# A change to a kernel

A Trainium2 kernel in raw Bass. Each change is traced through the code before it is run; then its result is given, and at the end why.

## The inputs

From the reference program:

~~~python
kernel_name = 'mk_perceiver_d1_seqx_r4_c587e0'
~~~

The reference program's inputs, by name, type and shape:

~~~text
x: float32 [4, 256, 256]
ctx_1024: float32 [4, 4096, 256]
L0_xattn_w_sim: float32 [768]
L0_xattn_b_sim: float32 [1]
L0_xattn_W_qv: float32 [1024, 256]
L0_xattn_b_qv: float32 [256]
L0_attn_Wq: float32 [256, 1024]
L0_attn_Wkv: float32 [256, 2048]
L0_attn_Wo: float32 [1024, 256]
L0_attn_bo: float32 [256]
L0_attn_rel_emb: float32 [32, 16]
L0_ffn_proj_w: float32 [8, 256]
L0_ffn_proj_b: float32 [8]
L0_ffn_expert_bias: float32 [8]
L0_ffn_fc1_w: float32 [8, 512, 256]
L0_ffn_fc1_b: float32 [8, 512]
L0_ffn_fc2_w: float32 [8, 256, 512]
L0_ffn_fc2_b: float32 [8, 256]
L0_ffn_sh1_w: float32 [1024, 256]
L0_ffn_sh1_b: float32 [1024]
L0_ffn_sh2_w: float32 [256, 1024]
L0_ffn_sh2_b: float32 [256]
~~~

## The kernel

This version passes the check below. Parts that the changes do not touch are left out, as marked.

~~~python
from contextlib import ExitStack
import numpy as np
import concourse.bass as bass
from concourse import mybir
F32 = mybir.dt.float32
R32 = mybir.dt.float32r
U32 = mybir.dt.uint32
ALU = mybir.AluOpType
ACT = mybir.ActivationFunctionType
AX = mybir.AxisListType
RMAX = bass.bass_isa.ReduceOp.max
RADD = bass.bass_isa.ReduceOp.add
P = 128
B, N, D = 4, 256, 256
TOK = B * N
TT = TOK // P
# ... lines 17 to 28 left out
BUCKETS, SPAN = 32, 512
E, EH, SH = 8, 512, 1024
CAP = -(-TOK * 2 * 5 // (E * 4))
GW = 2 * N - P
def wait_at(eng, sem, base, per, const, least=0):
    if isinstance(base, int):
        if base * per + const > 0:
            eng.wait_ge(sem, base * per + const)
    else:
        assert least * per + const > 0
        eng.wait_ge(sem, base * per + const)
def carry(eng, passed):
    eng.sem_inc(passed, 1)
class Mem:
    def __init__(self, nc, ctx, stage):
        self.nc, self.ctx, self.stage, self.sems = nc, ctx, stage, []
    def sb(self, name, shape, dt=F32):
        return self.ctx.enter_context(self.nc.sbuf_tensor(f"{self.stage}_{name}", shape, dt))
    def psum(self, name, shape, dt=F32):
        return self.ctx.enter_context(self.nc.psum_tensor(f"{self.stage}_{name}", shape, dt))
    def sem(self, name):
        self.sems.append(self.nc.alloc_semaphore(f"{self.stage}_{name}"))
        return self.sems[-1]
# ... lines 52 to 55 left out
def stage_norm1(nc, g, dram):
    with ExitStack() as ctx:
# ... lines 58 to 66 left out
        oh_in, rel_in, table_done = m.sem("oh_in"), m.sem("rel_in"), m.sem("table_done")
        x_in = [m.sem(f"x_in{i}") for i in range(2)]
        ident_ok, half_ok, stats_ok, mv_ok, var_ok = (m.sem(n) for n in ("ident_ok", "half_ok", "stats_ok", "mv_ok", "var_ok"))
        rstd_ok, e_ok, turned, eT_ok = (m.sem(n) for n in ("rstd_ok", "e_ok", "turned", "eT_ok"))
        with nc.Block() as block:
            @block.sync
            def _(sp):
# ... lines 74 to 86 left out
            def _(pool):
# ... lines 88 to 101 left out
            def _(dve):
# ... lines 103 to 110 left out
                dve.tensor_scalar(var[:, :], mv[:, :, 1], EPS, None, ALU.add).then_inc(var_ok, 1)
                dve.wait_ge(rstd_ok, 1)
                for t in range(TT):
                    dve.tensor_scalar(g.e[:, t, :], g.x[:, t, :], mv[:, t, 0:1], rstd[:, t:t + 1],
                                      ALU.subtract, ALU.mult).then_inc(e_ok, 1)
            @block.tensor
            def _(pe):
# ... lines 118 to 129 left out
            def _(act):
                act.wait_ge(table_done, 1)
                act.mul(g.table[:, :], pB[0:H, :], DH ** 0.5).then_inc(g.table_ok, 1)
# ... lines 133 to 140 left out
def stage_cross(nc, g, dram):
    with ExitStack() as ctx:
# ... lines 143 to 162 left out
        s = {n: m.sem(n) for n in names}
# ... lines 164 to 175 left out
        with nc.Block() as block:
            @block.sync
            def _(sp):
# ... lines 179 to 188 left out
                sp.dma_start(dram["bias_table"].rearrange("q h (r c) -> (q h) r c", c=SPAN),
                             g.table[:, :].unsqueeze(1).broadcast_to([H, P, SPAN])).then_inc(g.table_out, 16)
                sp.wait_ge(g.table_out, 16)
            @block.tensor
            def _(pe):
# ... lines 194 to 233 left out
            def _(act):
# ... lines 235 to 278 left out
            def _(pool):
# ... lines 280 to 302 left out
            def _(dve):
                def make_q(b, nxt):
                    if nxt:
                        wait_at(dve, s["ql_ok"], b, 1, nxt)
                    for kt in range(KT):
                        ins = dve.tensor_scalar(q_raw[:, kt, :], g.eT[:, b + nxt, kt, :], g.wcol[:, kt, 2:3],
                                                g.wcol[:, kt, 1:2], ALU.mult, ALU.add)
# ... lines 310 to 314 left out
                def join(b, part_no):
                    def link(ins, step):
                        ins.then_inc(s["join"], 1)
                        wait_at(dve, s["join"], b, JOIN, step)
                    cols = bass.ds(b * (IT * CS), IT * CS)
                    if part_no == -2:
                        top = g.rowmax[:, bass.ds(b * IT, IT)]
                        mx = maxes[:, cols].rearrange("p (t c) -> p t c", c=CS)
                        link(dve.tensor_reduce(top, mx, AX.X, ALU.max), 1)
                        dve.tensor_tensor(below[:, :, :], mx, top.unsqueeze(2).broadcast_to([P, IT, CS]),
                                          ALU.subtract).then_inc(s["below_ok"], 1)
                    elif part_no == -1:
                        wait_at(dve, s["w8_ok"], b, 1, 1)
                        link(dve.tensor_tensor(wl[:, :, :], w8[:, :, :],
                                               sums[:, cols].rearrange("p (t c) -> p t c", c=CS), ALU.mult), 2)
                        link(dve.tensor_reduce(total[:, :], wl[:, :, :], AX.X, ALU.add), 3)
                        link(dve.reciprocal(rtotal[:, :], total[:, :]), 4)
                        link(dve.tensor_tensor(wn[:, :, :], w8[:, :, :],
                                               rtotal[:, :].unsqueeze(2).broadcast_to([P, IT, CS]), ALU.mult), 5)
                    else:
                        c = part_no
                        for it in range(IT):
                            acc = g.hq[:, b * IT + it, :]
                            if c == 0:
                                ins = dve.tensor_scalar(acc, part[:, it, c, :], wn[:, it, c:c + 1], None, ALU.mult)
                            else:
                                ins = dve.scalar_tensor_tensor(out=acc, in0=part[:, it, c, :], scalar=wn[:, it, c:c + 1],
                                                               in1=acc, op0=ALU.mult, op1=ALU.add)
                        link(ins, 6 + c)
                JOIN = 5 + CS
                def slot(b, k, last_batch):
# ... lines 346 to 359 left out
                    if k >= 2 and k % 2 == 0 and not (last_batch and k - 2 >= SLOTS):
# ... lines 361 to 364 left out
                        dve.reduce_max(maxes[:, bass.ds(col, 1)], pS[:, it, :], AX.X).then_inc(s["maxed"], 1)
                        wait_at(dve, s["maxed"], b, SLOTS // 2, n + 1)
                        dve.tensor_scalar(negmax[:, bass.ds(col, 1)], maxes[:, bass.ds(col, 1)], -1.0, None,
                                          ALU.mult).then_inc(s["neg_ok"], 1)
# ... lines 369 to 380 left out
                for t in range(TT):
                    dve.tensor_tensor_reduce(junk[:, t % 2, :], g.e[:, t, :], g.w1row[:, :], 1.0, 0.0, ALU.mult, ALU.add,
# ... lines 383 to 387 left out
def stage_mix(nc, g, dram):
    with ExitStack() as ctx:
# ... lines 390 to 411 left out
        s = {n: m.sem(n) for n in names}
        with nc.Block() as block:
            @block.sync
            def _(sp):
                sp.dma_start(bq[:, :], dram["b_qv"][None, :].broadcast_to([P, D])).then_inc(s["bq_in"], 16)
            @block.gpsimd
            def _(pool):
# ... lines 419 to 424 left out
                pool.tensor_tensor(g.x[:, :, :], g.x[:, :, :], bq[:, :].unsqueeze(1).broadcast_to([P, TT, D]),
                                   ALU.add).then_inc(s["x_ok"], 1)
# ... lines 427 to 440 left out
            def _(pe):
# ... lines 442 to 493 left out
            def _(act):
# ... lines 495 to 513 left out
            def _(dve):
                steps = [0]
                def link(ins):
                    steps[0] += 1
                    ins.then_inc(s["chain"], 1)
                    dve.wait_ge(s["chain"], steps[0])
                dve.scalar_tensor_tensor(out=rm[:, :], in0=g.rowmax[:, :], scalar=g.bsim[:, 0:1], in1=g.ew1[:, :],
                                         op0=ALU.add, op1=ALU.add).then_inc(s["rm_ok"], 1)
# ... lines 522 to 524 left out
                link(dve.tensor_reduce(bmax[:, :], pairs(rmall), AX.X, ALU.max))
                dve.tensor_tensor(pairs(below), pairs(rm), over(bmax), ALU.subtract).then_inc(s["below_ok"], 1)
                dve.wait_ge(s["wxall_ok"], 1)
                link(dve.tensor_reduce(bsum[:, :], pairs(wxall), AX.X, ALU.add))
                link(dve.reciprocal(brec[:, :], bsum[:, :]))
                dve.tensor_tensor(pairs(wnorm), pairs(wx), over(brec), ALU.mult).then_inc(s["wnorm_ok"], 1)
# ... lines 531 to 533 left out
                def hq_parts(b):
# ... lines 535 to 537 left out
                    dve.tensor_tensor(eh_raw[:, b, :, :], pN[:, b, :, :], g.eT[:, b, :, :], ALU.mult).then_inc(s["eh_raw_ok"], 1)
# ... lines 539 to 542 left out
                def weights(b):
                    for kt in range(KT):
                        ins = dve.scalar_tensor_tensor(out=w14_raw[:, b, kt, :], in0=g.wqv[:, 3 * KT + kt, :],
                                                       scalar=hcT[:, kt, b:b + 1], in1=g.wqv[:, kt, :],
                                                       op0=ALU.mult, op1=ALU.add)
                    ins.then_inc(s["w14_raw_ok"], 1)
                def normalise(b):
                    for it in range(IT):
                        dve.wait_ge(s["mixed"], b * IT + it + 1)
                        tile = g.x[:, b * IT + it, :]
                        dve.tensor_tensor(tile, tile, pX[it][:, 0:D], ALU.add).then_inc(s["x1_ok"], 1)
# ... lines 554 to 561 left out
                    dve.tensor_scalar(var[:, b * IT:(b + 1) * IT], mv[:, b * IT:(b + 1) * IT, 1], EPS, None,
                                      ALU.add).then_inc(s["var_ok"], 1)
                    dve.wait_ge(s["rstd_ok"], b + 1)
                    for t in tiles:
                        dve.tensor_scalar(n2[:, t, :], g.x[:, t, :], mv[:, t, 0:1], rstd[:, t:t + 1],
                                          ALU.subtract, ALU.mult).then_inc(s["n2_ok"], 1)
# ... lines 568 to 592 left out
def stage_values(nc, g, dram):
    with ExitStack() as ctx:
# ... lines 595 to 600 left out
        s = {n: m.sem(n) for n in names}
        wv_in = [m.sem(f"wv_in{i}") for i in range(2)]
        with nc.Block() as block:
            @block.sync
            def _(sp):
# ... lines 606 to 615 left out
            def _(pe):
# ... lines 617 to 627 left out
            def _(act):
# ... lines 629 to 637 left out
            def _(dve):
# ... lines 639 to 648 left out
            def _(pool):
                pool.wait_ge(s["bo_in"], 16)
                pool.tensor_tensor(g.x[:, :, :], g.x[:, :, :], bo[:, :].unsqueeze(1).broadcast_to([P, TT, D]),
                                   ALU.add).then_inc(s["bo_ok"], 1)
        g.used.append(m)
def stage_heads(nc, g, dram):
    with ExitStack() as ctx:
# ... lines 656 to 661 left out
        qk = [[(m.sb(f"{c}h{i}", [P, TOK], R32), m.sb(f"{c}l{i}", [P, TOK], R32)) for c in "qk"] for i in range(2)]
# ... lines 663 to 669 left out
        s = {n: m.sem(n) for n in names}
        bias_in = [m.sem(f"bias_in{i}") for i in range(2)]
# ... lines 672 to 683 left out
        with nc.Block() as block:
            @block.sync
            def _(sp):
# ... lines 687 to 703 left out
            def _(pe):
# ... lines 705 to 749 left out
                for _ in range(2):
                    pe.sem_inc(s["ol_ok"], 1)
# ... lines 752 to 755 left out
            def _(act):
# ... lines 757 to 805 left out
            def _(pool):
# ... lines 807 to 816 left out
                def slot(i, k, last):
                    if k >= 1 and not (last and k - 1 >= UB):
# ... lines 819 to 821 left out
                        for a in range(2 * IT):
                            ins = pool.tensor_scalar(prob[u % 2][:, a, :], prob[u % 2][:, a, :],
                                                     recip[:, u % 2, a:a + 1], 1.0, ALU.mult, ALU.mult)
# ... lines 825 to 834 left out
            def _(dve):
# ... lines 836 to 840 left out
                def slot(i, k, last):
                    if k >= 1 and not (last and (k - 1) // B + 1 >= 2):
                        low_of_qk(i, (k - 1) // B + 1, (k - 1) % B)
                    if not (last and k >= UB):
# ... lines 845 to 850 left out
                        for h in range(2):
                            for it in range(IT):
                                a = h * IT + it
                                ins = dve.tensor_tensor_reduce(
                                    prob[k % 2][:, a, :], pS[:, a, :], bias[par][:, h, P - it * P:P - it * P + N],
                                    -DH ** -0.5, 3.0e38, ALU.add, ALU.min, negmax[:, k % 2, a:a + 1])
# ... lines 857 to 866 left out
                    if k >= 3 and not (last and k - 3 >= UB):
# ... lines 868 to 870 left out
                        for h in range(2):
                            o = [a[h * DH:(h + 1) * DH, i * 2 + pair, b * N:(b + 1) * N] for a in g.oT]
                            ins = dve.tensor_tensor(o[1], pO[u % 2][0:DH, h, :], o[0].bitcast(F32), ALU.subtract)
# ... lines 874 to 878 left out
def stage_out(nc, g, dram):
    with ExitStack() as ctx:
# ... lines 881 to 886 left out
        zeros = m.sb("zeros", [P, CAP * D // P])
# ... lines 888 to 892 left out
        s = {n: m.sem(n) for n in names}
        wo_in = [m.sem(f"wo_in{i}") for i in range(4)]
        PPP = PAIRS // 4
        with nc.Block() as block:
            @block.sync
            def _(sp):
# ... lines 899 to 910 left out
                for e in range(E):
                    sp.dma_start(dram["places"][e, 0:CAP, :].rearrange("c d -> (c d)").rearrange("(p n) -> p n", p=P),
# ... lines 913 to 915 left out
            def _(pool):
# ... lines 917 to 933 left out
            def _(pe):
# ... lines 935 to 956 left out
            def _(act):
# ... lines 958 to 973 left out
            def _(dve):
# ... lines 975 to 982 left out
                def normalise(t):
                    dve.wait_ge(s["rstd_ok"], t + 1)
                    dve.tensor_scalar(g.n3[:, t, :], g.x[:, t, :], mv[:, t, 0:1], rstd[:, t:t + 1],
                                      ALU.subtract, ALU.mult).then_inc(s["n3_ok"], 1)
# ... lines 987 to 991 left out
                for t in range(TT):
                    dve.wait_ge(s["mixed"], t + 1)
                    dve.tensor_tensor(g.x[:, t, :], g.x[:, t, :], pX[t % 3][:, 0:D], ALU.add).then_inc(s["x_ok"], 1)
# ... lines 995 to 999 left out
                    dve.tensor_scalar(var[:, t:t + 1], mv[:, t, 1:2], EPS, None, ALU.add).then_inc(s["var_ok"], 1)
# ... lines 1001 to 1007 left out
def stage_ffn(nc, g, dram):
    with ExitStack() as ctx:
        m = Mem(nc, ctx, "ffn")
        HALVES = 2
        TOKH = TOK // HALVES
        pH = [m.psum(f"pH{i}", [P, 512]) for i in range(2)]
        pR = [m.psum(f"pR{i}", [P, TOK]) for i in range(2)]
        pY = [m.psum(f"pY{i}", [P, 512]) for i in range(2)]
        sh1, sh2 = g.sh1, g.sh2
        zT = g.sh1_raw[0:E, 0, :]
        h_raw = m.sb("h_raw", [P, 4, TOKH])
        h = (g.oT[0][:, :, 0:TOKH], g.oT[0][:, :, TOKH:TOK])
        iota_i, iota_f = m.sb("iota_i", [P, E], mybir.dt.int32), m.sb("iota_f", [P, E])
        earlier = m.sb("earlier", [P, P])
        sig, top8 = m.sb("sig", [P, TT, E]), m.sb("top8", [P, TT, 8])
        pr = m.sb("pr", [P, TT, E])
        col = {n: m.sb(n, [P, TT]) for n in ("smax", "rmax", "psum_", "rsum", "two", "rtwo")}
        idx8 = m.sb("idx8", [P, TT, 8], U32)
        eidx, w2 = m.sb("eidx", [P, TT, 2]), m.sb("w2", [P, TT, 2])
        hot, hotw = m.sb("hot", [P, TT, 2, E]), m.sb("hotw", [P, TT, 2, E])
# ... lines 1028 to 1042 stand in the diff
        rows_of = [min(P, CAP - r * P) for r in range(RT)]
        pXT = pR[0][:, :].rearrange("p (k c) -> p k c", k=KT)
        up_raw = [me.sb(f"up_raw{i}", [P, KT, EH]) for i in range(2)]
        down_raw = [me.sb(f"down_raw{i}", [P, HT, D]) for i in range(2)]
        halves = g.oT[1][:, :, :].rearrange("p a (b c) -> p (a b) c", c=EH)
        up = [[halves[:, KT * (2 * i + j):KT * (2 * i + j + 1), :] for j in range(2)] for i in range(2)]
        quarters = g.oT[1][:, :, :].rearrange("p a (b c) -> p (a b) c", c=D)
        down = [[quarters[:, HT * (4 + 2 * i + j):HT * (5 + 2 * i + j), :] for j in range(2)] for i in range(2)]
        b2 = me.sb("b2", [P, E, D])
        rows = [g.sh2_raw[:, RT * i:RT * (i + 1), :] for i in range(2)]
        xT = [a[:, :, 0:CAP] for a in sh1]
        flat = g.oT[0][:, :, :].rearrange("p a b -> p (a b)")
        eh = [[flat[:, (2 * i + j) * HT * CAP:(2 * i + j + 1) * HT * CAP].rearrange("p (h c) -> p h c", h=HT)
               for j in range(2)] for i in range(2)]
        eh_raw = [a.rearrange("p a b -> p (a b)")[:, 0:HT * CAP].rearrange("p (h c) -> p h c", h=HT)
                  for a in (h_raw[:, :, :], g.n3[:, :, :])]
        y = [junk[i][:, 0:RT * D].rearrange("p (r d) -> p r d", r=RT) for i in range(2)]
        back = [g.sh1_raw[:, :, :].rearrange("p a (b d) -> p (a b) d", d=D), g.sh2_raw[:, :, :]]
        names = ("turned", "xTh_ok", "xTl_ok", "w1h_ok", "w1l_ok", "w2h_ok", "w2l_ok", "h_done", "gelu_ok", "hh_ok",
# ... lines 1062 to 1069 stand in the diff
        def experts(one):
            def run(eng):
                for par in range(2):
                    one(0, par, E)
                with eng.Fori(1, LAST) as i:
                    for par in range(2):
                        one(i, par, E)
                for par in range(2):
                    one(LAST, par, 1 - par)
            return run
        with nc.Block() as block:
            @block.sync
            def _(sp):
                def weights1(e, i):
                    sp.dma_start(up_raw[i][:, :, :], dram["fc1"][e]).then_inc(w1_in[i], 16)
                def weights2(e, i):
                    sp.dma_start(down_raw[i][:, :, :], dram["fc2"][e]).then_inc(w2_in[i], 16)
                def places(e, i):
                    part = dram["places"][e]
                    sp.dma_start(rows[i][:, 0:RT - 1, :],
                                 part[0:(RT - 1) * P, :].rearrange("(r p) d -> p r d", p=P)).then_inc(rows_in[i], 16)
                    sp.dma_start(rows[i][0:rows_of[-1], RT - 1, :], part[(RT - 1) * P:CAP, :]).then_inc(rows_in[i], 16)
                for i in range(2):
                    weights1(i, i)
                    weights2(i, i)
                sp.dma_start(b2[:, :, :], dram["fc2_b"][None, :, :].broadcast_to([P, E, D])).then_inc(b2_in, 16)
                sp.wait_ge(g.scattered, 16 * 2 * TT)
                for i in range(2):
                    places(i, i)
                def store(i, e):
                    at(sp, q["y_ok"], i, 2 * RT, RT * (e + 1))
                    carry(sp, g.sp_passed)
                    out, p = dram["results"][i * 2 + e], e % 2
# ... lines 1103 to 1108 stand in the diff
                        carry(sp, g.sp_passed)
                        weights1(i * 2 + (par + 2), par)
                        at(sp, q["w2l_ok"], i, 2, par + 1)
                        carry(sp, g.sp_passed)
                        weights2(i * 2 + (par + 2), par)
                        at(sp, q["turned"], i, 2, par + 1)
                        carry(sp, g.sp_passed)
                        places(i * 2 + (par + 2), par)
                    if not isinstance(i, int) or i + par > 0:
                        store(i, par - 1)
# ... lines 1119 to 1125 stand in the diff
            def _(pool):
                pool.iota(iota_i[:, :], pattern=[[1, E]], base=0, channel_multiplier=0).then_inc(s["iota_ok"], 1)
                pool.memset(earlier[:, :], 1.0).then_inc(s["tri_ok"], 1)
                pool.wait_ge(s["tri_ok"], 1)
                pool.affine_select(out=earlier[:, :], in_=earlier[:, :], compare_op=ALU.is_gt, fill=0.0, base=0,
                                   pattern=[[-1, P]], channel_multiplier=1).then_inc(s["tri_ok"], 1)
                pool.wait_ge(g.shb2_in, 16)
                pool.tensor_tensor(g.x[:, :, :], g.x[:, :, :], g.shb2[:, :].unsqueeze(1).broadcast_to([P, TT, D]),
                                   ALU.add).then_inc(s["xb_ok"], 1)
                def low_of_h(u):
                    pool.wait_ge(s["hh_ok"], u + 1)
                    pool.tensor_tensor(h[1][:, u % MT, :], h_raw[:, u % 4, :], h[0][:, u % MT, :].bitcast(F32),
                                       ALU.subtract).then_inc(s["hl_ok"], 1)
                def low_of_w(i, e):
                    at(pool, q["w1h_ok"], i, 2, e + 1)
                    p = e % 2
                    pool.tensor_tensor(up[p][1][:, :, :], up_raw[p][:, :, :], up[p][0][:, :, :].bitcast(F32),
                                       ALU.subtract).then_inc(q["w1l_ok"], 1)
# ... lines 1144 to 1158 stand in the diff
                def one(i, par, left):
                    if left > 1:
# ... lines 1161 to 1175 stand in the diff
                    u = half * MT + mt
                    if u >= 2:
                        pe.wait_ge(s["gelu_ok"], u - 1)
                    for kt in range(KT):
                        mm = three_passes(pe, pH[u % 2][:, :], [a[:, kt, mt * P:(mt + 1) * P] for a in sh1],
                                          [a[:, kt, half * TOKH:(half + 1) * TOKH] for a in g.nT], kt == 0, kt == KT - 1)
                    mm.then_inc(s["h_done"], 1)
                def shared(t):
                    if t % 4 == 0:
                        pe.wait_ge(s["hl_ok"], MT if t == 0 else POOL_H)
                        if t:
                            pe.wait_ge(s["hl2_ok"], HALVES * MT - POOL_H)
                    if t >= 2:
                        pe.wait_ge(s["y_ok"], t - 1)
                    for mt in range(MT):
                        mm = three_passes(pe, pY[t % 2][:, 0:D], [a[:, mt, t % 4 * P:(t % 4 + 1) * P] for a in h],
                                          [a[:, mt, :] for a in sh2], mt == 0, mt == MT - 1)
                    mm.then_inc(s["y_done"], 1)
                def pick(u):
                    t, k = u // 2, u % 2
                    if u >= 2:
                        pe.wait_ge(s["ranked"], u - 1)
# ... lines 1198 to 1238 left out
                for mt in range(MT):
# ... lines 1240 to 1244 left out
                def turn(i, e):
                    at(pe, rows_in[e % 2], i, 32, 32 * (e // 2 + 1))
                    at(pe, q["xTl_ok"], i, 2, e)
                    for kt in range(KT):
                        for r in range(RT):
                            n = rows_of[r]
# ... lines 1251 to 1253 left out
                def layer1(i, e):
                    at(pe, q["w1l_ok"], i, 2, e + 1)
                    at(pe, q["xTl_ok"], i, 2, e + 1)
                    for ht in range(HT):
                        at(pe, q["gelu_ok"], i, 2 * HT, e * HT + ht - 1)
                        for kt in range(KT):
                            mm = three_passes(pe, pH[ht % 2][:, 0:CAP], [a[:, kt, ht * P:(ht + 1) * P] for a in up[e % 2]],
                                              [a[:, kt, :] for a in xT], kt == 0, kt == KT - 1)
                        mm.then_inc(q["h_done"], 1)
                def layer2(i, par):
                    at(pe, q["w2l_ok"], i, 2, par + 1)
                    at(pe, q["hl_ok"], i, 2, par + 1)
                    for r in range(RT):
                        n = rows_of[r]
                        c = par * RT + r
                        at(pe, q["y_ok"], i, 2 * RT, max(c - 1, 0))
# ... lines 1270 to 1272 left out
                        mm.then_inc(q["y_done"], 1)
# ... lines 1274 to 1279 left out
                pe.wait_ge(s["ranked"], 2 * TT)
                pe.wait_ge(s["gelu_ok"], HALVES * MT)
                turn(0, 0)
                layer1(0, 0)
                turn(0, 1)
                pe.wait_ge(s["y_ok"], TT)
                experts(one)(pe)
            @block.scalar
            def _(act):
                act.wait_ge(g.gateb_in, 16)
                act.wait_ge(s["gated"], 1)
                act.activation(zT, pR[0][0:E, :], ACT.Identity, bias=g.gate_b[:, 0:1]).then_inc(s["zT_ok"], 1)
                act.wait_ge(g.b1_in, 32)
# ... lines 1293 to 1299 stand in the diff
                    if u >= MT:
                        act.wait_ge(s["y_done"], 4)
                    act.activation(h[0][:, u % MT, :], h_raw[:, u % 4, :], ACT.Copy).then_inc(s["hh_ok"], 1)
                act.wait_ge(s["z_turned"], 1)
                act.activation(sig[:, :, :], pR[1][:, 0:TT * E].rearrange("p (t e) -> p t e", e=E), ACT.Exp,
                               scale=-1.0).then_inc(s["neg_ok"], 1)
                for u in range(4):
                    gelu(u)
                act.wait_ge(s["own_turned"], 1)
                act.wait_ge(s["blank_ok"], 4)
# ... lines 1310 to 1313 left out
                def high_of_w1(i, e):
                    at(act, w1_in[e % 2], i, 16, 16 * (e // 2 + 1))
                    at(act, q["h_done"], i, 2 * HT, HT * (e - 1))
                    act.activation(up[e % 2][0][:, :, :], up_raw[e % 2][:, :, :], ACT.Copy).then_inc(q["w1h_ok"], 1)
                def high_of_w2(i, e):
                    at(act, w2_in[e % 2], i, 16, 16 * (e // 2 + 1))
                    at(act, q["y_done"], i, 2 * RT, RT * (e - 1))
                    act.activation(down[e % 2][0][:, :, :], down_raw[e % 2][:, :, :], ACT.Copy).then_inc(q["w2h_ok"], 1)
                def high_of_x(i, e):
                    at(act, q["turned"], i, 2, e + 1)
                    at(act, q["h_done"], i, 2 * HT, HT * e)
                    act.activation(xT[0][:, :, :], pXT[:, :, 0:CAP], ACT.Copy).then_inc(q["xTh_ok"], 1)
                for u in range(4, HALVES * MT):
                    gelu(u)
                    if u % MT == 5:
                        high_of_w1(0, u // MT)
                    if u % MT == 7:
                        high_of_w2(0, u // MT)
                def gelu_e(i, e):
                    at(act, q["hl_ok"], i, 2, e - 1)
                    for ht in range(HT):
                        at(act, q["h_done"], i, 2 * HT, e * HT + ht + 1)
                        act.activation(eh_raw[e % 2][:, ht, :], pH[ht % 2][:, 0:CAP], ACT.Gelu,
                                       bias=g.b1[:, bass.ds(i * (2 * HT) + (e * HT + ht), 1)]).then_inc(q["gelu_ok"], 1)
                def high_of_h(i, e):
                    at(act, q["gelu_ok"], i, 2 * HT, (e + 1) * HT)
                    at(act, q["y_done"], i, 2 * RT, RT * (e - 1))
                    act.activation(eh[e % 2][0][:, :, :], eh_raw[e % 2][:, :, :], ACT.Copy).then_inc(q["hh_ok"], 1)
# ... lines 1342 to 1357 left out
            def _(dve):
                steps = [0]
                def link(ins):
                    steps[0] += 1
                    ins.then_inc(s["chain"], 1)
                    dve.wait_ge(s["chain"], steps[0])
# ... lines 1364 to 1366 left out
                link(dve.tensor_copy(iota_f[:, :], iota_i[:, :]))
                some = g.ident[:, :].unsqueeze(1).broadcast_to([P, TT, P])
                for table in (ownT[0][:, :], ownT[1][:, :], hotT[:, 0, :], hotT[:, 1, :]):
                    dve.tensor_tensor(table.rearrange("p (t c) -> p t c", c=P), some, some,
                                      ALU.subtract).then_inc(s["blank_ok"], 1)
                dve.wait_ge(s["neg_ok"], 1)
                link(dve.tensor_scalar(sig[:, :, :], sig[:, :, :], 1.0, None, ALU.add))
                link(dve.reciprocal(sig[:, :, :], sig[:, :, :]))
                dve.wait_ge(g.ebias_in, 16)
                link(dve.tensor_tensor(sig[:, :, :], sig[:, :, :], g.ebias[:, :].unsqueeze(1).broadcast_to([P, TT, E]), ALU.add))
                link(dve.tensor_scalar(sig[:, :, :], sig[:, :, :], 1e-12, None, ALU.max))
                link(dve.tensor_reduce(col["smax"][:, :], sig[:, :, :], AX.X, ALU.max))
                link(dve.reciprocal(col["rmax"][:, :], col["smax"][:, :]))
                link(dve.tensor_tensor(pr[:, :, :], sig[:, :, :], wide(col["rmax"][:, :], E), ALU.mult))
                link(dve.tensor_reduce(col["psum_"][:, :], pr[:, :, :], AX.X, ALU.add))
                link(dve.reciprocal(col["rsum"][:, :], col["psum_"][:, :]))
                link(dve.tensor_tensor(pr[:, :, :], pr[:, :, :], wide(col["rsum"][:, :], E), ALU.mult))
                for t in range(TT):
                    ins = dve.max(top8[:, t, :], pr[:, t, :])
                link(ins)
                for t in range(TT):
                    ins = dve.max_index(out=idx8[:, t, :], in_max=top8[:, t, :], in_values=pr[:, t, :])
                link(ins)
                link(dve.tensor_copy(eidx[:, :, :], idx8[:, :, 0:2]))
                link(dve.tensor_tensor(col["two"][:, :], top8[:, :, 0], top8[:, :, 1], ALU.add))
                link(dve.tensor_scalar(col["two"][:, :], col["two"][:, :], 1e-12, None, ALU.max))
                link(dve.reciprocal(col["rtwo"][:, :], col["two"][:, :]))
                link(dve.tensor_tensor(w2[:, :, :], top8[:, :, 0:2], wide(col["rtwo"][:, :], 2), ALU.mult))
                for k in range(2):
                    ins = dve.tensor_tensor(hot[:, :, k, :], iota_f[:, :].unsqueeze(1).broadcast_to([P, TT, E]),
                                            wide(eidx[:, :, k], E), ALU.is_equal)
                link(ins)
                for k in range(2):
                    ins = dve.tensor_tensor(hotw[:, :, k, :], hot[:, :, k, :], wide(w2[:, :, k], E), ALU.mult)
                link(ins)
                link(dve.tensor_tensor(any_[:, :, :], hot[:, :, 0, :], hot[:, :, 1, :], ALU.add))
                link(dve.tensor_tensor(own[:, :, :], hotw[:, :, 0, :], hotw[:, :, 1, :], ALU.add))
                dve.scalar_tensor_tensor(out=own2[:, :, :], in0=any_[:, :, :], scalar=-1.0, in1=own[:, :, :],
                                         op0=ALU.add, op1=ALU.add).then_inc(s["own_ok"], 1)
# ... lines 1406 to 1409 left out
                def rank_pair(u):
                    t, k = u // 2, u % 2
                    dve.wait_ge(s["picked"], u + 1)
                    mine = w2[:, t, k:k + 1]
                    if u >= 2:
                        dve.wait_ge(s["ranked"], u - 1)
                    if t:
                        dve.tensor_scalar(junk[k][:, 0:t * P], pR[u % 2][:, 0:t * P], mine, None, ALU.is_ge, ALU.add,
                                          accum_out=counts[:, t, k, 0:1])
                    dve.tensor_scalar(junk[k][:, t * P:TOK], pR[u % 2][:, t * P:TOK], mine, None, ALU.is_gt, ALU.add,
                                      accum_out=counts[:, t, k, 1:2])
                    dve.scalar_tensor_tensor(out=junk[k][:, TOK:TOK + P], in0=pR[u % 2][:, t * P:(t + 1) * P], scalar=mine,
                                             in1=earlier[:, :], op0=ALU.is_equal, op1=ALU.mult,
                                             accum_out=counts[:, t, k, 2:3]).then_inc(s["ranked"], 1)
                def add_shared(t):
# ... lines 1425 to 1455 stand in the diff
                    at(dve, q["xTh_ok"], i, 2, e + 1)
                    dve.tensor_tensor(xT[1][:, :, :], pXT[:, :, 0:CAP], xT[0][:, :, :].bitcast(F32),
                                      ALU.subtract).then_inc(q["xTl_ok"], 1)
                def low_of_h(i, e):
                    at(dve, q["hh_ok"], i, 2, e + 1)
                    dve.tensor_tensor(eh[e % 2][1][:, :, :], eh_raw[e % 2][:, :, :], eh[e % 2][0][:, :, :].bitcast(F32),
                                      ALU.subtract).then_inc(q["hl_ok"], 1)
# ... lines 1463 to 1468 stand in the diff
                        dve.tensor_tensor(y[par][0:n, r, :], pY[(par * RT + r) % 2][0:n, 0:D], b2[0:n, bass.ds(i * 2 + par, 1), :].rearrange("p a d -> p (a d)"),
                                          ALU.add).then_inc(q["y_ok"], 1)
                def one(i, par, left):
                    if left > 1:
                        low_of_x(i, par + 2)
                    rows_out(i, par)
                    if left > 0:
                        low_of_h(i, par + 1)
                low_of_x(0, 0)
# ... lines 1478 to 1489 stand in the diff
    for stage in g.used:
        nc.clear_and_free_semaphores(stage.sems)
    g.used.clear()
    nc.all_engine_barrier()
def program(nc, dram):
    with ExitStack() as ctx:
        g = Shared()
        m = Mem(nc, ctx, "all")
        g.used = []
        g.x = m.sb("x", [P, TT, D])
        g.ident = m.sb("ident", [P, P])
        g.nT = (m.sb("nTh", [P, KT, TOK], R32), m.sb("nTl", [P, KT, TOK], R32))
        g.sp_passed, g.dve_passed, g.pool_passed = (m.sem(n) for n in ("sp_passed", "dve_passed", "pool_passed"))
        g.table_ok, g.table_out = m.sem("table_ok"), m.sem("table_out")
        mid = ExitStack()
        with mid:
# ... lines 1506 to 1512 left out
            g.wcol_in, g.row_in = c.sem("wcol_in"), c.sem("row_in")
            g.bsim = c.sb("bsim", [P, 1])
            g.rowmax = c.sb("rowmax", [P, TT])
            g.table = c.sb("table", [H, SPAN])
            g.wqv = c.sb("wqv", [P, 4 * KT, D])
            g.wqv_in = c.sem("wqv_in")
            with ExitStack() as sets:
# ... lines 1520 to 1523 left out
                g.T_in = [c.sem(f"T_in{i}") for i in range(2)]
                g.N_in = [c.sem(f"N_in{i}") for i in range(2)]
                g.cTh_ok, g.cTl_ok = c.sem("cTh_ok"), c.sem("cTl_ok")
# ... lines 1527 to 1531 left out
        with ExitStack() as late:
            c = Mem(nc, late, "at")
            g.oT = (c.sb("oTh", [P, PAIRS, TOK], R32), c.sb("oTl", [P, PAIRS, TOK], R32))
            with ExitStack() as vals:
# ... lines 1536 to 1538 left out
                g.x_kept = c.sem("x_kept")
                g.wqk_in = [c.sem(f"wqk_in{i}") for i in range(2)]
                g.v_ok = [c.sem(f"v_ok{i}") for i in range(2)]
# ... lines 1542 to 1544 left out
            with ExitStack() as ffn:
# ... lines 1546 to 1555 left out
                g.scatter, g.gather = c.sb("scatter", [P, TT, 2], U32), c.sb("gather", [P, TT, 2], U32)
                g.share = c.sb("share", [P, TT, 2])
                g.ebias_in, g.sh1_in, g.sh2_in, g.b1_in, g.shb2_in = (
                    c.sem(n) for n in ("ebias_in", "sh1_in", "sh2_in", "b1_in", "shb2_in"))
                g.places_clear, g.gateb_in, g.scattered, g.share_ok = (
                    c.sem(n) for n in ("places_clear", "gateb_in", "scattered", "share_ok"))
                stage_out(nc, g, dram)
                stage_ffn(nc, g, dram)
def bucket_table():
# ... lines 1565 to 1571 left out
    table = np.zeros((BUCKETS, SPAN), np.float32)
    table[bucket, np.arange(2 * N - 1)] = 1
    return table
# ... lines 1575 to 1601 left out
        "fc1": I["L0_ffn_fc1_w"].reshape(E, EH, KT, P).transpose(0, 3, 2, 1),
        "fc2": I["L0_ffn_fc2_w"].reshape(E, D, EH // P, P).transpose(0, 3, 2, 1),
        "fc2_b": I["L0_ffn_fc2_b"],
    }
    return {k: np.ascontiguousarray(v) for k, v in d.items()}
def kernel(**inputs):
    from concourse import bacc
    from concourse.bass_utils import run_bass_kernel_spmd
    arrays = layout({k: np.asarray(v) for k, v in inputs.items()})
    nc = bacc.Bacc("TRN2", target_bir_lowering=False, num_devices=1)
    dram = {k: nc.dram_tensor(k, v.shape, mybir.dt.from_np(v.dtype), kind="ExternalInput").ap() for k, v in arrays.items()}
# ... lines 1613 to 1618 stand in the diff
    r = run_bass_kernel_spmd(nc, [arrays], core_ids=[0])
    return r.results[0]["out"]
~~~

## The check

Each version is built for the chip and then run in the instruction-level simulator with its race detector on. The run must end, and the outputs must be finite and agree with the reference within bounds. A version can fail by a data race, a semaphore race, a deadlock, NaN or inf, wrong values, a read of memory that it has not written, or a refusal by the build. The simulator fills memory that was never written with NaN and refuses most reads of bytes that still belong to an earlier tile. The race detector takes semaphore waits and drains, with what follows from them, as order. Queue order serves between TensorE's matmuls and transposes, except in the row-tile case below; on another engine it does not order a compute instruction's write after an earlier compute instruction's read, whatever the distance. It also counts as data races, when nothing orders them, two engines on one PSUM bank and 32-partition quadrant, reads included; two matmuls from different row tiles of one tiling mode into one bank and quadrant; and two Pool instructions in which different Q7 cores both read or both write the same 16 partitions, the cores being counted from each operand's start partition. A wait on an engine's compute instruction covers its earlier compute instructions. Most reads of SBUF or PSUM bytes last written under another tensor's name are refused, padding included.

## Change 1, to the kernel above

~~~diff
--- before.py
+++ after.py
@@ -1028,15 +1028,17 @@
         any_, own, own2 = m.sb("any", [P, TT, E]), m.sb("own", [P, TT, E]), m.sb("own2", [P, TT, E])
         ownT = (m.sb("ownTh", [P, TOK], R32), m.sb("ownTl", [P, TOK], R32))
         hotT = m.sb("hotT", [P, 2, TOK], R32)
-        counts = m.sb("counts", [P, TT, 2, 3])
-        rank, kept, place, row, placek = (m.sb(n, [P, TT, 2]) for n in ("rank", "kept", "place", "row", "placek"))
+        counts = m.sb("counts", [P, TT, 2, 4])
+        rank, kept, place, row, rowk, share, part2 = (m.sb(n, [P, TT, 2]) for n in
+                                                         ("rank", "kept", "place", "row", "rowk", "share", "part2"))
+        swap, stay = m.sb("swap", [P, TT]), m.sb("stay", [P, TT])
         junk = [m.sb(f"junk{i}", [P, TOK + P]) for i in range(2)]
         names = ("iota_ok", "tri_ok", "gated", "zT_ok", "z_turned", "blank_ok", "chain", "neg_ok", "own_ok", "own_turned", "hot_turned", "ownTh_ok",
                  "ownTl_ok", "hotT_ok", "picked", "ranked", "counts_ok",
-                 "h_done", "gelu_ok", "hh_ok", "hl_ok", "hl2_ok", "y_done", "y_ok", "place_ok", "xb_ok")
+                 "h_done", "gelu_ok", "hh_ok", "hl_ok", "hl2_ok", "y_done", "y_ok", "placed", "place_ok", "xb_ok")
         s = {n: m.sem(n) for n in names}
         MT = SH // P
-        POOL_H = 12
+        POOL_H = 8
         me = Mem(nc, ctx, "exp")
         RT = -(-CAP // P)
         HT = EH // P
@@ -1062,8 +1064,9 @@
                  "hl_ok", "y_done", "y_ok", "sum_ok", "result_out")
         q = {n: me.sem(n) for n in names}
         b2_in = me.sem("b2_in")
-        w1_in, w2_in, rows_in, y_out = ([me.sem(f"{n}{i}") for i in range(2)] for n in ("w1_in", "w2_in", "rows_in", "y_out"))
-        back_in = [me.sem(f"back_in{t}") for t in range(TT)]
+        w1_in, w2_in, rows_in, y_out, y_early = ([me.sem(f"{n}{i}") for i in range(2)] for n in
+                                                 ("w1_in", "w2_in", "rows_in", "y_out", "y_early"))
+        back_in = [[me.sem(f"back_in{k}_{t}") for t in range(TT)] for k in range(2)]
         LAST = E // 2 - 1
         def at(eng, sem, base, per, const):
             wait_at(eng, sem, base, per, const, least=1)
@@ -1103,6 +1106,11 @@
                     sp.dma_start(out[0:(RT - 1) * P, :].rearrange("(r p) d -> p r d", p=P),
                                  y[p][:, 0:RT - 1, :]).then_inc(y_out[p], 16)
                     sp.dma_start(out[(RT - 1) * P:CAP, :], y[p][0:rows_of[-1], RT - 1, :]).then_inc(y_out[p], 16)
+                    if not (isinstance(i, int) and 2 * i + e == E - 1):
+                        out = dram["early"][i * 2 + e]
+                        sp.dma_start(out[0:(RT - 1) * P, :].rearrange("(r p) d -> p r d", p=P),
+                                     y[p][:, 0:RT - 1, :]).then_inc(y_early[p], 16)
+                        sp.dma_start(out[(RT - 1) * P:CAP, :], y[p][0:rows_of[-1], RT - 1, :]).then_inc(y_early[p], 16)
                 def one(i, par, left):
                     if left > 1:
                         at(sp, q["w1l_ok"], i, 2, par + 1)
@@ -1119,7 +1127,7 @@
                 experts(one)(sp)
                 store(LAST, 1)
                 for t in range(TT):
-                    sp.wait_ge(q["sum_ok"], 2 * (t + 1))
+                    sp.wait_ge(q["sum_ok"], TT + t + 1)
                     sp.dma_start(dram["out"].rearrange("b (t p) d -> (b t) p d", p=P)[t], g.x[:, t, :]).then_inc(q["result_out"], 16)
                 sp.wait_ge(q["result_out"], 16 * TT)
             @block.gpsimd
@@ -1144,15 +1152,13 @@
                     at(pool, q["w2h_ok"], i, 2, e + 1)
                     pool.tensor_tensor(down[p][1][:, :, :], down_raw[p][:, :, :], down[p][0][:, :, :].bitcast(F32),
                                        ALU.subtract).then_inc(q["w2l_ok"], 1)
-                for u in range(MT):
+                for u in range(POOL_H):
                     low_of_h(u)
                 low_of_w(0, 0)
-                for u in range(MT, POOL_H):
-                    low_of_h(u)
-                pool.wait_ge(s["place_ok"], 1)
                 pool.wait_ge(g.places_clear, 16 * E)
                 every_place = dram["places"].rearrange("e c d -> (e c) d")
                 for t in range(TT):
+                    pool.wait_ge(s["place_ok"], t + 1)
                     for k in range(2):
                         pool.indirect_dma_start(every_place, bass.IndirectOffsetOnAxis(ap=g.scatter[:, t, k:k + 1], axis=0),
                                                 g.n3[:, t, :], None).then_inc(g.scattered, 16)
@@ -1161,15 +1167,16 @@
                         low_of_w(i, par + 2)
                 low_of_w(0, 1)
                 experts(one)(pool)
-                for i in range(2):
-                    pool.wait_ge(y_out[i], 32 * (E // 2))
-                pool.wait_ge(g.share_ok, 2)
-                table = dram["results"].rearrange("e c d -> (e c) d")
-                for t in range(TT):
-                    for k in range(2):
+                pool.wait_ge(g.share_ok, 4)
+                for k, name in ((0, "early"), (1, "results")):
+                    stored = y_out if k else y_early
+                    pool.wait_ge(stored[0], 32 * (E // 2))
+                    pool.wait_ge(stored[1], 32 * (E // 2 + k - 1))
+                    table = dram[name].rearrange("e c d -> (e c) d")
+                    for t in range(TT):
                         pool.indirect_dma_start(back[k][:, t, :], None, table,
                                                 bass.IndirectOffsetOnAxis(ap=g.gather[:, t, k:k + 1], axis=0)
-                                                ).then_inc(back_in[t], 16)
+                                                ).then_inc(back_in[k][t], 16)
             @block.tensor
             def _(pe):
                 def hidden(half, mt):
@@ -1293,7 +1300,7 @@
                 def gelu(u):
                     act.wait_ge(s["h_done"], u + 1)
                     if u >= 4:
-                        act.wait_ge(s["hl_ok"], u - 3)
+                        act.wait_ge(*((s["hl_ok"], u - 3) if u - 3 <= POOL_H else (s["hl2_ok"], u - 3 - POOL_H)))
                     act.activation(h_raw[:, u % 4, :], pH[u % 2][:, :], ACT.Gelu,
                                    bias=g.shb1[:, u % MT:u % MT + 1]).then_inc(s["gelu_ok"], 1)
                     act.wait_ge(s["gelu_ok"], u + 1)
@@ -1425,31 +1432,47 @@
                     dve.wait_ge(s["y_done"], t + 1)
                     dve.tensor_tensor(g.x[:, t, :], g.x[:, t, :], pY[t % 2][:, 0:D], ALU.add).then_inc(s["y_ok"], 1)
                 dve.memset(counts[:, 0, :, 0], 0.0).then_inc(s["counts_ok"], 1)
+                dve.tensor_scalar(counts[:, :, :, 3], eidx[:, :, :], float(TOK), None, ALU.mult).then_inc(s["counts_ok"], 1)
+                def places_of(t):
+                    dve.wait_ge(s["counts_ok"], 2)
+                    dve.wait_ge(s["ranked"], 2 * t + 2)
+                    dve.tensor_reduce(place[:, t, :], counts[:, t, :, :], AX.X, ALU.add).then_inc(s["placed"], 1)
+                    dve.wait_ge(s["placed"], t + 1)
+                    dve.tensor_copy(g.scatter[:, t, :], place[:, t, :]).then_inc(s["place_ok"], 1)
+                def rank_next(u):
+                    rank_pair(u)
+                    if u % 2 == 0 and u:
+                        places_of(u // 2 - 1)
                 for u in range(5):
-                    rank_pair(u)
+                    rank_next(u)
                 dve.wait_ge(s["xb_ok"], 1)
                 for t in range(4):
                     add_shared(t)
-                    rank_pair(5 + 2 * t)
-                    rank_pair(6 + 2 * t)
+                    rank_next(5 + 2 * t)
+                    rank_next(6 + 2 * t)
                 for u in range(13, 2 * TT):
-                    rank_pair(u)
-                dve.wait_ge(s["counts_ok"], 1)
-                dve.wait_ge(s["ranked"], 2 * TT)
-                link(dve.tensor_reduce(rank[:, :, :], counts[:, :, :, :], AX.X, ALU.add))
-                link(dve.tensor_scalar(kept[:, :, :], rank[:, :, :], float(CAP), None, ALU.is_lt))
-                link(dve.scalar_tensor_tensor(out=place[:, :, :], in0=eidx[:, :, :], scalar=float(TOK), in1=rank[:, :, :],
-                                              op0=ALU.mult, op1=ALU.add))
-                dve.tensor_copy(g.scatter[:, :, :], place[:, :, :]).then_inc(s["place_ok"], 1)
-                link(dve.scalar_tensor_tensor(out=row[:, :, :], in0=eidx[:, :, :], scalar=float(CAP), in1=rank[:, :, :],
-                                              op0=ALU.mult, op1=ALU.add))
-                link(dve.tensor_tensor(placek[:, :, :], row[:, :, :], kept[:, :, :], ALU.mult))
-                dve.tensor_tensor(g.share[:, :, :], w2[:, :, :], kept[:, :, :], ALU.mult).then_inc(g.share_ok, 1)
-                dve.tensor_copy(g.gather[:, :, :], placek[:, :, :]).then_inc(g.share_ok, 1)
+                    rank_next(u)
+                places_of(TT - 1)
                 for u in range(POOL_H, HALVES * MT):
                     dve.wait_ge(s["hh_ok"], u + 1)
                     dve.tensor_tensor(h[1][:, u % MT, :], h_raw[:, u % 4, :], h[0][:, u % MT, :].bitcast(F32),
                                       ALU.subtract).then_inc(s["hl2_ok"], 1)
+                link(dve.tensor_reduce(rank[:, :, :], counts[:, :, :, 0:3], AX.X, ALU.add))
+                link(dve.tensor_scalar(kept[:, :, :], rank[:, :, :], float(CAP), None, ALU.is_lt))
+                link(dve.scalar_tensor_tensor(out=row[:, :, :], in0=eidx[:, :, :], scalar=float(CAP), in1=rank[:, :, :],
+                                              op0=ALU.mult, op1=ALU.add))
+                link(dve.tensor_tensor(rowk[:, :, :], row[:, :, :], kept[:, :, :], ALU.mult))
+                link(dve.tensor_tensor(share[:, :, :], w2[:, :, :], kept[:, :, :], ALU.mult))
+                link(dve.tensor_tensor(swap[:, :], rowk[:, :, 0], rowk[:, :, 1], ALU.is_gt))
+                link(dve.tensor_scalar(stay[:, :], swap[:, :], -1.0, 1.0, ALU.mult, ALU.add))
+                link(dve.tensor_tensor(row[:, :, 0], rowk[:, :, 0], rowk[:, :, 1], ALU.min))
+                link(dve.tensor_tensor(row[:, :, 1], rowk[:, :, 0], rowk[:, :, 1], ALU.max))
+                dve.tensor_copy(g.gather[:, :, :], row[:, :, :]).then_inc(g.share_ok, 2)
+                for k in range(2):
+                    link(dve.tensor_tensor(part2[:, :, 0], share[:, :, k], stay[:, :], ALU.mult))
+                    link(dve.tensor_tensor(part2[:, :, 1], share[:, :, 1 - k], swap[:, :], ALU.mult))
+                    link(dve.tensor_tensor(g.share[:, :, k], part2[:, :, 0], part2[:, :, 1], ALU.add))
+                    dve.sem_inc(g.share_ok, 1)
                 for t in range(4, TT):
                     add_shared(t)
                 def low_of_x(i, e):
@@ -1463,6 +1486,7 @@
                 def rows_out(i, par):
                     dve.wait_ge(b2_in, 16)
                     at(dve, y_out[par], i, 32, 0)
+                    at(dve, y_early[par], i, 32, 0)
                     for r in range(RT):
                         n = rows_of[r]
                         at(dve, q["y_done"], i, 2 * RT, par * RT + r + 1)
@@ -1478,12 +1502,13 @@
                 low_of_x(0, 1)
                 low_of_h(0, 0)
                 experts(one)(dve)
-                for t in range(TT):
-                    dve.wait_ge(back_in[t], 32)
-                    for k in range(2):
+                for k in range(2):
+                    for t in range(TT):
+                        dve.wait_ge(back_in[k][t], 16)
+                        if k:
+                            dve.wait_ge(q["sum_ok"], t + 1)
                         dve.scalar_tensor_tensor(out=g.x[:, t, :], in0=back[k][:, t, :], scalar=g.share[:, t, k:k + 1],
                                                  in1=g.x[:, t, :], op0=ALU.mult, op1=ALU.add).then_inc(q["sum_ok"], 1)
-                        dve.wait_ge(q["sum_ok"], 2 * t + k + 1)
 class Shared:
     pass
 def give_back(nc, g):
@@ -1613,6 +1638,7 @@
     dram["bias_table"] = nc.dram_tensor("bias_table", (PAIRS, 2, P * SPAN), F32, kind="Internal").ap()
     dram["x_kept"] = nc.dram_tensor("x_kept", (P, TT, D), F32, kind="Internal").ap()
     dram["places"] = nc.dram_tensor("places", (E, TOK, D), F32, kind="Internal").ap()
+    dram["early"] = nc.dram_tensor("early", (E - 1, CAP, D), F32, kind="Internal").ap()
     dram["results"] = nc.dram_tensor("results", (E, CAP, D), F32, kind="Internal").ap()
     dram["out"] = nc.dram_tensor("out", (B, N, D), F32, kind="ExternalOutput").ap()
     program(nc, dram)
~~~

### Trace

1. Hunks in order.
 - Buffers: `counts` goes to `[P, TT, 2, 4]`; `rowk`, `share`, `part2`, `swap`, `stay` are new; `placed` is a new semaphore; `POOL_H` goes from 12 to 8.
 - Semaphores: `y_early[2]`, `back_in[2][TT]`.
 - SP: a second store of `y[p]` to `early`, except for expert 7; the output waits `TT + t + 1`.
 - Pool: 8 low halves, scatter per tile on `place_ok`, gathers with k outermost.
 - ACT: `gelu` waits on `hl_ok` or `hl2_ok`.
 - DVE: `places_of`, sorted rows and shares, an extra wait in `rows_out`, the final sum with k outermost.
 - DRAM: `early` `(E - 1, CAP, D)`.

2. Space and names. New SBUF per partition is 64 B for `counts`, 128 B for `share` and `part2`, and 64 B for `swap` and `stay`. `placek` is exchanged for `rowk`. Growth is small. Seven names meet seven targets. The local `share` is `ffn_share`, while `g.share` carries the prefix `ff`. There are 12 more semaphores; the total has left-out parts and cannot be formed.

3. Is `counts` complete when `places_of(t)` reduces it? Column 3 and the t = 0 zero column give `counts_ok` = 2, which is waited on. Columns 0 to 2 end with `ranked`. `rank_next(2)` issues pair 2, then `places_of(0)` waits ranked 2. `rank_next(14)` calls `places_of(6)`, which waits 14. The closing `places_of(7)` waits 16. The sum is rank + eidx·1024, the old place. `placed` ≥ t+1 separates the reduce from the copy to `g.scatter`, and Pool waits `place_ok` ≥ t+1 before reading column t. Later DVE writes touch other columns.

4. `h_raw` has four slots. gelu(8) waits `hl_ok` 5 and gelu(11) waits `hl_ok` 8, both reachable. gelu(12) has u-3 = 9 > 8, so it waits `hl2_ok` 1, which is DVE's low half of u = 8 in slot 0. gelu(15) waits `hl2_ok` 4, u = 11. Each is the reader of the slot being overwritten. `shared(4)` waits `hl_ok` 8 and `hl2_ok` 16-8 = 8, so all sixteen are covered. Overwriting `h[1]` for u ≥ 8 follows `y_done` 4 through ACT and `hh_ok`.

5. Can step 4 close a cycle? `hl2_ok` 1 now comes only after DVE's pair 15, so after PE's pick 15. On PE, `hidden(1, 5)` has u = 13 and waits `gelu_ok` 12, met by gelu(11), with no DVE low half needed. `hidden(1, 6)` waits `gelu_ok` 13, so gelu(12), so `hl2_ok` 1, so pick 15. A pick placed after `hidden(1, 6)` would hang. The old gelu(15) needed only Pool's 12 low halves, so this edge is new. The body after `for mt in range(MT):` is left out. DVE's order places pairs 5 to 12 around `shared(0..3)`, and `hidden(1, 3)` needs gelu(9), which follows ACT's `y_done` 4, so those four `shared` calls come earlier. That leaves at most the last few picks beside the hidden loop. The printed lines show no cycle, but this stays open as a risk.

6. Other blocking paths. Pool's `low_of_w(0, 0)` needs ACT's copies after gelu(5) and gelu(7), both before any `hl2_ok` wait. The scatters need `place_ok`, DVE's ranks need neither Pool's scatter nor gelu(12), and `low_of_w(0, 1)` needs ACT after gelu(13) and gelu(15), which DVE releases. No ring appears there.

7. Stores. `store(0, 0)` is the first, on `early[0]`. In the loop i = 1 writes experts 1 and 2, i = 2 writes 3 and 4; the tail writes 5 and 6, and `store(3, 1)` has 2·3+1 = 7 and skips. Indices 0 to 6 fit the seven blocks. `y_early[0]` receives 4·32 = 128 and `y_early[1]` 3·32 = 96; Pool waits 32·4 and 32·(4+0-1) = 96 for k = 0. For k = 1 it waits 128 on both `y_out`. These are full totals, so no partial DMA count can satisfy them.

8. Reuse of `y[par]`. `rows_out(i, par)` waits 32·i on `y_out` and on `y_early`. At i = 3, par = 1 the prior experts are 1, 3, 5, giving 96 in each. The next store of that parity cannot be issued until these rows exist, so no later DMA contributes. i = 0 emits no wait and needs none.

9. Does k = 0 ever point at expert 7? Kept rows of one token lie in two different experts, so the minimum lies at or below expert 6. A dropped row is 0 with share 0. With rowk0 > 0 and rowk1 dropped, swap = 1, row 0 becomes 0 and its share is share[1] = 0, while k = 1 gets share[0]. With equal zeros stay = 1 and both read row 0. `stay` = 1 - swap. For k = 1 the value is share1·stay + share0·swap. All correct, and every `early` row below CAP is written.

10. Hazards in that chain. `row` is overwritten after the linked read into `rowk`; `part2` is rewritten after the linked sum; `g.gather` copies `row` after its max is linked. Its increment of 2 plus two `sem_inc` of 1 makes 4, the value Pool waits for. `sem_inc` is not a completion signal by itself, but each stands behind a `link` wait on the write of `g.share`. The increment of 2 departs from the Trainium skill's overview, which says compute semaphores increment by 1; no printed check refuses it, so it is a residual build risk.

11. Early gather destinations. `back[0]` lies in `g.sh1_raw`; in this stage its only visible other use is `zT`, long consumed before experts. `back[1]` lies in `g.sh2_raw`, where `rows` feed PE's `turn` for expert 7. Those gathers wait `y_out[1]` = 128, after expert 7's result, hence after its turn. Only the safe buffer is filled early.

12. Final sum. k = 0 issues increments 1 to 8. At k = 1, tile t waits `sum_ok` ≥ t+1, its own k = 0 addition; VectorE is a strict FIFO, so the count names that instruction. SP waits 9+t, the k = 1 addition of tile t. `back_in[k][t]` gets one DMA of 16. The read of `g.x` after `add_shared` is ordered through `y_early` and the expert chain.

13. Weighing. No fault follows from the printed lines. The riskiest new access is the k = 0 gather, started while expert 7 is still in work; it is closed by `pool.wait_ge(stored[1], 32 * (E // 2 + k - 1))` and the min/max of rows. What remains is the unseen placement of the last picks (hang) and the increment of 2 (build). The forecast is a pass.

Verdict before the run: it passes the check (chance of passing: 77 in 100).

### Result

The version passed the check.

## Why change 1 passed

A near version failed with a data race:

~~~text
RaceCondition: Single-core race (core 0)
WRITE(ffn_junk0) without proper synchronization with prior op READ(ffn_junk0) that updates exp_y_early to 144, but this WRITE only waited on exp_y_early >= 128. The prior op is SDMA packets on HWDGE queue of SP (qSPDynamicHW) engines 0,1,2,3,4,5,6,7,8,9,10,11,12,13,14,15 (#134 on engine 0).
[cut]
~~~

From that version to this one:

~~~diff
--- before.py
+++ after.py
@@ -1065,6 +1065,6 @@
         q = {n: me.sem(n) for n in names}
         b2_in = me.sem("b2_in")
-        w1_in, w2_in, rows_in, y_out = ([me.sem(f"{n}{i}") for i in range(2)] for n in ("w1_in", "w2_in", "rows_in", "y_out"))
-        y_early = me.sem("y_early")
+        w1_in, w2_in, rows_in, y_out, y_early = ([me.sem(f"{n}{i}") for i in range(2)] for n in
+                                                 ("w1_in", "w2_in", "rows_in", "y_out", "y_early"))
         back_in = [[me.sem(f"back_in{k}_{t}") for t in range(TT)] for k in range(2)]
         LAST = E // 2 - 1
@@ -1110,6 +1110,6 @@
                         out = dram["early"][i * 2 + e]
                         sp.dma_start(out[0:(RT - 1) * P, :].rearrange("(r p) d -> p r d", p=P),
-                                     y[p][:, 0:RT - 1, :]).then_inc(y_early, 16)
-                        sp.dma_start(out[(RT - 1) * P:CAP, :], y[p][0:rows_of[-1], RT - 1, :]).then_inc(y_early, 16)
+                                     y[p][:, 0:RT - 1, :]).then_inc(y_early[p], 16)
+                        sp.dma_start(out[(RT - 1) * P:CAP, :], y[p][0:rows_of[-1], RT - 1, :]).then_inc(y_early[p], 16)
                 def one(i, par, left):
                     if left > 1:
@@ -1170,7 +1170,7 @@
                 pool.wait_ge(g.share_ok, 4)
                 for k, name in ((0, "early"), (1, "results")):
-                    pool.wait_ge(y_early if k == 0 else y_out[0], 32 * ((E - 1) if k == 0 else E // 2))
-                    if k == 1:
-                        pool.wait_ge(y_out[1], 32 * (E // 2))
+                    stored = y_out if k else y_early
+                    pool.wait_ge(stored[0], 32 * (E // 2))
+                    pool.wait_ge(stored[1], 32 * (E // 2 + k - 1))
                     table = dram[name].rearrange("e c d -> (e c) d")
                     for t in range(TT):
@@ -1487,4 +1487,5 @@
                     dve.wait_ge(b2_in, 16)
                     at(dve, y_out[par], i, 32, 0)
+                    at(dve, y_early[par], i, 32, 0)
                     for r in range(RT):
                         n = rows_of[r]
~~~

The change makes SP read the `y[p]` tile of every expert but expert 7 twice: once into `results`, counted by `y_out[p]`, and once into `early`, counted by `y_early[p]`. DVE refills that tile two experts later. The place most likely to break is this reuse. It is kept right by `at(dve, y_early[par], i, 32, 0)`, standing beside the older `y_out` wait: at `i` = 3, par 0, it waits for 96, both early stores of experts 0, 2 and 4.

The near version had one shared `y_early` and no such wait in `rows_out`. Its message reports a WRITE of `ffn_junk0`, the memory behind `y[0]`, against an SDMA READ that takes `exp_y_early` to 144, with only 128 covered. With 32 per expert, 144 is the first early store of expert 4, so the unordered write is likely expert 6's. How the detector credited 128 is not printed.

A full `y_out` count says nothing of an early DMA that SP issues after the stores it counts, and `store` issues an expert's `early` stores after its `results` stores. In this version the early path has its own full count before the write. Splitting by parity also makes that count match the tile being refilled.

The early gather itself is safe because Pool waits for 128 and 96, and the smaller of a token's two `rowk` values, a dropped one counting as 0, never lies in expert 7.

The trace in hindsight. Step 8 closed the deciding risk: `rows_out` waits for both store paths of the same parity, which is what the near version lacked. Step 2 has a false count: "There are 12 more semaphores". `placed` adds 1, `y_early` adds 2 and `back_in` grows from 8 to 16, so the total is 11. Step 5 left the placement of the last picks open because those lines are left out; the pass shows there is no hang in the checked build. Step 10's doubt about the increment of 2 is settled for the build and simulator only; the chip was not run.

To carry over. When a change adds a second DMA that reads a reused buffer, issued after the first, check that the next writer's waits cover that DMA too, as by its own full count per buffer, and not only the first DMA.
